# A change to a kernel

A Trainium2 kernel in raw Bass for eight cores. Each change is traced through the code before it is run; then its result is given, and at the end why.

## The inputs

From the reference program:

~~~python
kernel_name = 'mk_prb_d1_jaxref_1024_7dd415'
def setup_inputs(seed: int = 0):
    np.random.seed(seed)
    _w = jnp.asarray
    def _L0_attn_setup():
        import jax, jax.numpy as jnp
        from jax import lax
        import numpy as np
        import math
        EMBED_DIM = 1024
        NUM_HEADS = 16
        REDUCTION = 2
        key = jax.random.key(seed)
        ks = jax.random.split(key, 11)
        B, N, C = (2, 4096, EMBED_DIM)
        s = 1.0 / math.sqrt(C)
        return {'x': jax.random.normal(ks[0], (B, N, C), jnp.float32), 'q_w': jax.random.normal(ks[1], (C, C), jnp.float32) * s, 'q_b': jax.random.normal(ks[2], (C,), jnp.float32) * s, 'k_w': jax.random.normal(ks[3], (C, C), jnp.float32) * s, 'k_b': jax.random.normal(ks[4], (C,), jnp.float32) * s, 'v_w': jax.random.normal(ks[5], (C, C), jnp.float32) * s, 'v_b': jax.random.normal(ks[6], (C,), jnp.float32) * s, 'conv_w': jax.random.normal(ks[7], (C, 1, 3), jnp.float32) * 0.5, 'conv_b': jax.random.normal(ks[8], (C,), jnp.float32) * 0.1, 'out_w': jax.random.normal(ks[9], (C, C), jnp.float32) * s, 'out_b': jax.random.normal(ks[10], (C,), jnp.float32) * s}
    _L0_attn_in = _L0_attn_setup()
    def _L0_ffn_setup():
        import jax, jax.numpy as jnp
        import numpy as np
        EPS = 1e-08
        def _ternary_linear(x, w):
            alpha = jnp.mean(jnp.abs(w))
            w_t = jnp.sign(w) * (jnp.abs(w) > 0.5 * alpha).astype(w.dtype)
            w_q = w + jax.lax.stop_gradient(w_t - w)
            d = x.shape[-1]
            rms = jnp.sqrt(jnp.sum(x * x, axis=-1, keepdims=True)) / jnp.sqrt(jnp.asarray(d, x.dtype))
            x_norm = x / (rms + EPS)
            return jnp.einsum('bsd,fd->bsf', x_norm, w_q)
        key = jax.random.key(seed)
        k1, k2, k3 = jax.random.split(key, 3)
        d_model, d_ff = (1024, 4096)
        B, S = (4, 4096)
        x = jax.random.normal(k1, (B, S, d_model), dtype=jnp.float32)
        w_up = jax.random.normal(k2, (d_ff, d_model), dtype=jnp.float32) * 0.02
        w_down = jax.random.normal(k3, (d_model, d_ff), dtype=jnp.float32) * 0.02
        return {'x': x, 'w_up': w_up, 'w_down': w_down}
    _L0_ffn_in = _L0_ffn_setup()
    _d = {
        "L0_attn_x": _L0_attn_in["x"],
        "L0_attn_q_w": _L0_attn_in["q_w"],
        "L0_attn_q_b": _L0_attn_in["q_b"],
        "L0_attn_k_w": _L0_attn_in["k_w"],
        "L0_attn_k_b": _L0_attn_in["k_b"],
        "L0_attn_v_w": _L0_attn_in["v_w"],
        "L0_attn_v_b": _L0_attn_in["v_b"],
        "L0_attn_conv_w": _L0_attn_in["conv_w"],
        "L0_attn_conv_b": _L0_attn_in["conv_b"],
        "L0_attn_out_w": _L0_attn_in["out_w"],
        "L0_attn_out_b": _L0_attn_in["out_b"],
        "L0_ffn_w_up": _L0_ffn_in["w_up"],
        "L0_ffn_w_down": _L0_ffn_in["w_down"],
    }
    _x0 = _d["L0_attn_x"]
    _d["L0_attn_x"] = jax.random.normal(jax.random.fold_in(jax.random.key(seed), 1), (2, 8192, 1024), dtype=_x0.dtype)
    del _x0
    return _d
~~~

## The kernel

This version passes the check below.

~~~python
import numpy as np
import ml_dtypes
from contextlib import ExitStack
import concourse.bass as bass
import concourse.mybir as mybir
from concourse.bass_utils import run_bass_kernel_spmd
F32 = mybir.dt.float32
BF16 = mybir.dt.bfloat16
AF = mybir.ActivationFunctionType
ALU = mybir.AluOpType
AX = mybir.AxisListType
S, NQ, D, H, F = 8192, 2048, 1024, 16, 4096
CKV, QTS = 512, 512
G = D // 128
FG = F // 128
KV = S // 2
KVG = KV // 128
NCH = KV // CKV
NQT = NQ // QTS
QSUB = QTS // 128
DH = D // H
SCALE = 1.0 / float(np.sqrt(DH))
NB = 4
UR = 128 * NB
NU = S // UR
NOWN = NQ // UR
NGR = NU // 2
UW = 640
NJ = CKV // 128
WT = 1024
NPT = 4
NTERN = 64
NBLK = G * NQT
def w_tile(w, width, it):
    rows, cols = w.shape
    if cols >= width:
        r, c = divmod(it, cols // width)
        return (w[r * 128:(r + 1) * 128, c * width:(c + 1) * width],
                [[width, 128], [1, width]])
    rpt = 128 * (width // cols)
    return (w[it * rpt:(it + 1) * rpt, :].rearrange("(a p) c -> p a c", p=128),
            [[width, 128], [cols, rpt // 128], [1, cols]])
def wait_all(eng, pairs):
    for s, v in pairs:
        eng.wait_ge(s, v)
POS = (3, 1, 4, 2)
SUB = (1, 3, 0, 2)
FRONT = ([("Q", 0), ("Q", 1), ("K", 0), ("V", 0), ("Q", 2), ("Q", 3)]
         + [(k, n) for n in range(1, NGR) for k in ("K", "V")])
FIRST = {kn: 8 * i for i, kn in enumerate(FRONT)}
NACC = 8 * len(FRONT)
KST = {kn: 2 * i for i, kn in enumerate([kn for kn in FRONT if kn[0] != "V"])}
NKST = 2 * len(KST)
def build_nc():
    nc = bass.Bass("TRN2", target_bir_lowering=False)
    def din(name, shape):
        return nc.dram_tensor(name, shape, F32, kind="ExternalInput")
    x_rot = din("x_rot", [S, D])
    x_halo = din("x_halo", [NOWN, D])
    qwT_in = din("qwT", [D, D]); q_b = din("q_b", [128, G])
    kwT_in = din("kwT", [D, D]); k_b = din("k_b", [128, G])
    vwT_in = din("vwT", [D, D]); v_b = din("v_b", [128, G])
    owT_in = din("owT", [D, D]); out_b = din("out_b", [1, D])
    conv_w = din("conv_w", [128, 3 * G]); conv_b = din("conv_b", [128, G])
    wupT_in = din("wupT", [D, F])
    wdnT_in = din("wdnT", [F, D])
    y = nc.dram_tensor("y", [NQ, D], F32, kind="ExternalOutput")
    ident_in = nc.dram_tensor("ident", [128, 128], BF16, kind="ExternalInput")
    xo_sc = nc.dram_tensor("xo_sc", [D, NQ], BF16)
    q_sc = nc.dram_tensor("q_sc", [D, NQ], BF16)
    r1_sc = nc.dram_tensor("r1_sc", [NQ, 1], F32)
    kt_sc = nc.dram_tensor("kt_sc", [D, KV], BF16)
    vp_sc = nc.dram_tensor("vp_sc", [KV, D], BF16)
    wupT_sc = nc.dram_tensor("wupT_sc", [D, F], BF16)
    wdnT_sc = nc.dram_tensor("wdnT_sc", [F, D], BF16)
    es = ExitStack()
    def sb(name, shape, dt, scope=es):
        return scope.enter_context(nc.sbuf_tensor(name, shape, dt))
    def sem(name):
        return es.enter_context(nc.semaphore(name))
    def sems(name, n):
        return [sem(f"{name}{i}") for i in range(n)]
    qb_sb = sb("qb_sb", [128, G], F32)
    kb_sb = sb("kb_sb", [128, G], F32)
    vb_sb = sb("vb_sb", [128, G], F32)
    cb_sb = sb("cb_sb", [128, G], F32)
    cw_sb = sb("cw_sb", [128, 3 * G], F32)
    ones_bf = sb("ones_bf", [128, 32], BF16)
    half_f = sb("half_f", [128, 128], F32)
    ones_row_f = sb("ones_row_f", [1, 128], F32)
    ones_row_b = sb("ones_row_b", [1, 128], BF16)
    ones_sq = sb("ones_sq", [128, 128], F32)
    obc = sb("obc", [128, D], F32)
    thr_t = [sb(f"thr{i}", [128, 1], F32) for i in range(2)]
    nthr_t = [sb(f"nthr{i}", [128, 1], F32) for i in range(2)]
    asum = sb("asum", [128, NTERN + 2], F32)
    epsln = sb("epsln", [128, 1], F32)
    tiny = sb("tiny", [128, 1], F32)
    ident_sb = sb("ident_sb", [128, 128], BF16)
    scope_f = ExitStack()
    xbuf = [sb(f"xbuf{i}", [128, NB * D], F32, scope_f) for i in range(3)]
    nbuf = [sb(f"nbuf{i}", [128, NB * D], BF16, scope_f) for i in range(2)]
    qwT = sb("qwT_sb", [128, G * D], BF16, scope_f)
    kwT = sb("kwT_sb", [128, G * D], BF16, scope_f)
    vwT = sb("vwT_sb", [128, G * D], BF16, scope_f)
    xnT = [sb(f"xnT{i}", [128, G * 2 * UW], BF16, scope_f) for i in range(2)]
    xdT = [sb(f"xdT{i}", [128, G * CKV], BF16, scope_f) for i in range(2)]
    kst = [sb(f"kst{i}", [128, 4 * 512], BF16, scope_f) for i in range(3)]
    vst = [sb(f"vst{i}", [128, 2 * D], BF16, scope_f) for i in range(3)]
    cacc = [sb(f"cacc{i}", [128, CKV], F32, scope_f) for i in range(3)]
    stat = sb("stat", [128, 12], F32, scope_f)
    mv = [sb(f"mv{i}", [128, 2 * NB], F32, scope_f) for i in range(3)]
    lnt = [sb(f"lnt{i}", [128, 3 * NB], F32, scope_f) for i in range(3)]
    rmt = sb("rmt", [128, (4 + NOWN) * NB], F32, scope_f)
    halo_t = sb("halo_t", [128, G * NOWN], BF16, scope_f)
    scope_f.close()
    xh, ob_row = xbuf[2][0:NOWN, 0:D], xbuf[2][0:1, D:2 * D]
    attnT = sb("attnT", [128, G * NQ], BF16)
    scope_at = ExitStack()
    PTW = [sb(f"PTW{i}", [128, 1024], BF16, scope_at) for i in range(NPT)]
    rawb = sb("rawb", [128, QTS], F32, scope_at)
    denb = sb("denb", [128, QTS], F32, scope_at)
    recs = sb("recs", [128, QTS], F32, scope_at)
    prod = sb("prod", [128, QTS], F32, scope_at)
    ktg = [sb(f"ktg{i}", [128, KV], BF16, scope_at) for i in range(2)]
    vg = [sb(f"vg{i}", [128, KVG * 128], BF16, scope_at) for i in range(2)]
    qg = [sb(f"qg{i}", [128, NQ], BF16, scope_at) for i in range(2)]
    twb = [sb(f"twb{i}", [128, WT], F32, scope_at) for i in range(2)]
    tb = [sb(f"tb{i}", [128, WT], BF16, scope_at) for i in range(2)]
    tbf = [sb(f"tbf{i}", [128, WT], BF16, scope_at) for i in range(2)]
    scope_at.close()
    den = sb("den", [1, 1024], F32)
    rec = sb("rec", [1, 512], F32)
    recb = sb("recb", [1, 512], BF16)
    bcf = sb("bcf", [128, QTS], F32)
    ubuf = [sb(f"ubuf{i}", [128, D], F32) for i in range(2)]
    ysb = [sb(f"ysb{i}", [128, D], F32) for i in range(2)]
    wupT = sb("wupT_sb", [128, G * F], BF16)
    owT = sb("owT_sb", [128, G * D], BF16)
    xnT7 = sb("xnT7", [128, G * QTS], BF16)
    hT = sb("hT", [128, FG * QTS], BF16)
    h2s = [sb(f"h2s{i}", [128, QTS], BF16) for i in range(4)]
    wdb = [sb(f"wdb{i}", [128, D], BF16) for i in range(2)]
    r1row = sb("r1row", [1, NQ], BF16)
    bcf1a = sb("bcf1a", [128, NQ], BF16)
    pW3 = es.enter_context(nc.psum_tensor("pw3", [128, 1024], F32))
    pG, pH = pW3[:, 0:512], pW3[:, 512:1024]
    scope_t = ExitStack()
    pT = [scope_t.enter_context(nc.psum_tensor(f"pt{i}", [128, 1024], BF16))
          for i in range(2)]
    scope_t.close()
    pW = [es.enter_context(nc.psum_tensor(f"pw{i}", [128, 1024], F32))
          for i in range(3)] + [pW3]
    ps = [pW[i // 2][:, (i % 2) * 512:(i % 2) * 512 + 512] for i in range(8)]
    acc = ps[2:8]
    pNum, pDen, pSum = [ps[4], ps[5]], ps[6], ps[7]
    d_w, d_small, d_x = sems("d_w", 3), sem("d_small"), sems("d_x", 3)
    v_const, p_obc, v_obc = sem("v_const"), sem("p_obc"), sem("v_obc")
    v_hst, v_hag, a_hln, a_hrs, v_hnm, a_hn, p_ht, v_halo = (
        sem(n) for n in ("v_hst", "v_hag", "a_hln", "a_hrs", "v_hnm", "a_hn", "p_ht", "v_halo"))
    v_stat, v_aggr, a_ln, a_rs, v_nmr = (sem(n) for n in ("v_stat", "v_aggr", "a_ln", "a_rs", "v_nmr"))
    a_rms, v_r1, d_r1 = sem("a_rms"), sem("v_r1"), sem("d_r1")
    a_norm, p_tp, v_ev, g_s3 = (sem(n) for n in ("a_norm", "p_tp", "v_ev", "g_s3"))
    a_tap, v_mid, v_conv = sem("a_tap"), sem("v_mid"), sem("v_conv")
    d_xo = sems("d_xo", 2)
    p_acc, a_acc = sem("p_acc"), sem("a_acc")
    d_kst, d_vst = sems("d_kst", 3), sems("d_vst", 3)
    v_abs, v_asum, p_thr, v_thr = (sem(n) for n in ("v_abs", "v_asum", "p_thr", "v_thr"))
    d_kv = sems("d_kv", 2)
    p_qk, a_e, p_av, p_den, p_sum = (sem(n) for n in ("p_qk", "a_e", "p_av", "p_den", "p_sum"))
    v_raw, v_den, v_rcp, v_num, v_att = (sem(n) for n in ("v_raw", "v_den", "v_rcp", "v_num", "v_att"))
    d_tl, d_ts = sems("d_tl", 2), sems("d_ts", 2)
    v_cmp, v_tern = sem("v_cmp"), sem("v_tern")
    d_fw, d_ow, d_r1r, p_b1, v_b1 = sem("d_fw"), sem("d_ow"), sem("d_r1r"), sem("p_b1"), sem("v_b1")
    d_xf = sems("d_xf", 2)
    v_xn, p_up, a_g, v_h2, p_h2 = (sem(n) for n in ("v_xn", "p_up", "a_g", "v_h2", "p_h2"))
    a_l2, a_e2, v_s2, v_q2, v_rb, p_b2, v_b2 = (
        sem(n) for n in ("a_l2", "a_e2", "v_s2", "v_q2", "v_rb", "p_b2", "v_b2"))
    d_wd, d_res, d_y = sems("d_wd", 2), sems("d_res", 2), sems("d_y", 2)
    g_hs, p_dn, v_ob, v_y = sem("g_hs"), sem("p_dn"), sem("v_ob"), sem("v_y")
    SMALL = 8 * 16
    def n_slot(n, slot, of=2):
        return (n - slot + of - 1) // of
    front_end = ([(a_norm, NU), (p_tp, NU * NB), (v_ev, NU * NB), (g_s3, NU), (a_tap, G * NGR),
                  (v_conv, G * NGR), (p_acc, NACC), (a_acc, NACC), (d_r1, 16 * NOWN),
                  (d_xo[0], 32), (d_xo[1], 32)]
                 + [(d_kst[i], 16 * n_slot(NKST, i, 3)) for i in range(3)]
                 + [(d_vst[i], 16 * n_slot(2 * NGR, i, 3)) for i in range(3)])
    at_end = [(p_av, NBLK * KVG), (p_den, NBLK * KVG // 2), (v_att, NBLK), (p_sum, NBLK),
              (d_ts[0], 16 * NTERN // 2), (d_ts[1], 16 * NTERN // 2)]
    w_pair = (wupT_in, wdnT_in)
    def sub_rows(t, u, a):
        return t[u * UR:(u + 1) * UR, :].rearrange("(p a) c -> p a c", a=NB)[:, a, :]
    def sp_program(e):
        for vec, t in ((x_halo, xh), (out_b, ob_row), (ident_in, ident_sb[:, :])):
            e.dma_start(out=t, in_=vec[:, :]).then_inc(d_small, 16)
        for u in range(2):
            e.dma_start(out=xbuf[u][:, :],
                        in_=x_rot[u * UR:(u + 1) * UR, :].rearrange("(p a) c -> p (a c)", a=NB)
                        ).then_inc(d_x[u], 16)
        for vec, t in ((q_b, qb_sb), (k_b, kb_sb), (v_b, vb_sb), (conv_b, cb_sb), (conv_w, cw_sb)):
            e.dma_start(out=t[:, :], in_=vec[:, :]).then_inc(d_small, 16)
        for u in range(2, NU):
            if u == 2:
                e.wait_ge(a_hn, 1)
                e.wait_ge(p_obc, 2)
            else:
                e.wait_ge(a_norm, u - 2)
            e.dma_start(out=xbuf[u % 3][:, :],
                        in_=x_rot[u * UR:(u + 1) * UR, :].rearrange("(p a) c -> p (a c)", a=NB)
                        ).then_inc(d_x[u % 3], 16)
        wait_all(e, front_end)
        for g in range(G):
            if g >= 2:
                e.wait_ge(p_av, (g - 1) * NQT * KVG)
            e.dma_start(out=ktg[g % 2][:, :], in_=kt_sc[g * 128:(g + 1) * 128, :]).then_inc(d_kv[g % 2], 16)
            e.dma_start(out=qg[g % 2][:, :], in_=q_sc[g * 128:(g + 1) * 128, :]).then_inc(d_kv[g % 2], 16)
            e.dma_start(out=vg[g % 2][:, :],
                        in_=bass.AP(vp_sc, g * 128, [[D, 128], [128 * D, KVG], [1, 128]])
                        ).then_inc(d_kv[g % 2], 16)
            for qt in range(NQT):
                for j in range((g * NQT + qt) * 4, (g * NQT + qt) * 4 + 4):
                    b = j % 2
                    if 2 <= j < NTERN + 2:
                        e.wait_ge(v_abs, j - 1)
                    elif j >= NTERN + 2:
                        e.wait_ge(v_tern, j - NTERN - 1)
                    jj = j % NTERN
                    src_w, ap = w_tile(w_pair[jj // 32], WT, jj % 32)
                    e.dma_start(out=bass.AP(twb[b], 0, ap), in_=src_w).then_inc(d_tl[b], 16)
        wait_all(e, at_end)
        for g in range(G):
            e.dma_start(out=wupT[:, g * F:(g + 1) * F],
                        in_=wupT_sc[g * 128:(g + 1) * 128, 0:F]).then_inc(d_fw, 16)
        for qt in range(NQT):
            q0 = qt * QTS
            if qt >= 1:
                e.wait_ge(p_up, FG * qt)
            e.dma_start(out=bass.AP(xnT7, 0, [[G * QTS, 128], [QTS, G], [1, QTS]]),
                        in_=xo_sc[0:D, q0:q0 + QTS].rearrange("(g p) c -> p g c", p=128)
                        ).then_inc(d_xf[qt % 2], 16)
            for fc in range(FG):
                n = qt * FG + fc
                if n >= 2:
                    e.wait_ge(p_dn, n - 1)
                e.dma_start(out=wdb[fc % 2][:, :],
                            in_=wdnT_sc[fc * 128:(fc + 1) * 128, 0:D]).then_inc(d_wd[fc % 2], 16)
            for qs in range(QSUB):
                n = qt * QSUB + qs
                if n >= 2:
                    e.wait_ge(v_y, n - 1)
                e.dma_start(out=ubuf[qs % 2][:, :],
                            in_=sub_rows(x_rot, qt, SUB[qs])).then_inc(d_res[qs % 2], 16)
        e.wait_ge(d_y[0], 16 * NQT * QSUB // 2)
        e.wait_ge(d_y[1], 16 * NQT * QSUB // 2)
    def pool_program(e):
        for i, (src, t) in enumerate(((qwT_in, qwT), (kwT_in, kwT), (vwT_in, vwT))):
            e.dma_start(out=bass.AP(t, 0, [[G * D, 128], [D, G], [1, D]]),
                        in_=src[:, :].rearrange("(g p) c -> p g c", p=128)).then_inc(d_w[i], 16)
        def shifted(u):
            n, ul = divmod(u, 2)
            e.wait_ge(v_ev, NB * (u + 1))
            e.tensor_copy(bass.AP(xnT[n % 2], ul * UW + 1, [[G * 2 * UW, 128], [2 * UW, G], [1, 127]]),
                          bass.AP(xnT[n % 2], ul * UW + 256, [[G * 2 * UW, 128], [2 * UW, G], [1, 127]]))
            if u % 4 == 0:
                e.wait_ge(v_halo, 1)
                last = bass.AP(halo_t, u // 4, [[G * NOWN, 128], [NOWN, G], [1, 1]])
            else:
                pn, pul = divmod(u - 1, 2)
                last = bass.AP(xnT[pn % 2], pul * UW + 256 + 127, [[G * 2 * UW, 128], [2 * UW, G], [1, 1]])
            e.tensor_copy(bass.AP(xnT[n % 2], ul * UW, [[G * 2 * UW, 128], [2 * UW, G], [1, 1]]),
                          last).then_inc(g_s3, 1)
        def own_rows(u):
            n, ul = divmod(u, 2)
            e.dma_start(out=xo_sc[0:D, u * UR:(u + 1) * UR].rearrange("(g p) c -> p g c", p=128),
                        in_=bass.AP(xnT[n % 2], ul * UW + 128, [[G * 2 * UW, 128], [2 * UW, G], [1, UR]])
                        ).then_inc(d_xo[n % 2], 16)
            e.wait_ge(v_r1, 3 * u + 3)
            e.dma_start(out=r1_sc[u * UR:(u + 1) * UR, 0:1].rearrange("(a p) c -> p a c", p=128),
                        in_=rmt[:, (4 + u) * NB:(5 + u) * NB], allow_slow_non_contiguous=True).then_inc(d_r1, 16)
        def store_fm(kn, dst, col):
            for h in range(2):
                k = KST[kn] + h
                e.wait_ge(a_acc, FIRST[kn] + 4 * h + 4)
                e.dma_start(out=dst[h * 512:(h + 1) * 512, col:col + 512].rearrange("(g p) c -> p g c", p=128),
                            in_=kst[k % 3][:, :]).then_inc(d_kst[k % 3], 16)
        def store_rows(n):
            for h in range(2):
                k = 2 * n + h
                e.wait_ge(a_acc, FIRST["V", n] + 4 * h + 4)
                r0 = n * CKV + h * 256
                e.dma_start(out=vp_sc[r0:r0 + 256, :].rearrange("(j p) c -> p j c", p=128),
                            in_=vst[k % 3][:, :]).then_inc(d_vst[k % 3], 16)
        for n in range(NGR):
            for u in (2 * n, 2 * n + 1):
                shifted(u)
                if u < NOWN:
                    own_rows(u)
            if n == 0:
                store_fm(("Q", 0), q_sc, 0)
                store_fm(("Q", 1), q_sc, UR)
            else:
                if n == 2:
                    store_fm(("Q", 2), q_sc, 2 * UR)
                    store_fm(("Q", 3), q_sc, 3 * UR)
                store_fm(("K", n - 1), kt_sc, (n - 1) * CKV)
                store_rows(n - 1)
        store_fm(("K", NGR - 1), kt_sc, (NGR - 1) * CKV)
        store_rows(NGR - 1)
        for j in range(NTERN):
            b = j % 2
            e.wait_ge(v_tern, j + 1)
            dst_w, ap = w_tile((wupT_sc, wdnT_sc)[j // 32], WT, j % 32)
            e.dma_start(out=dst_w, in_=bass.AP(tbf[b], 0, ap)).then_inc(d_ts[b], 16)
        wait_all(e, at_end)
        e.dma_start(out=bass.AP(owT, 0, [[G * D, 128], [D, G], [1, D]]),
                    in_=owT_in[:, :].rearrange("(g p) c -> p g c", p=128)).then_inc(d_ow, 16)
        e.dma_start(out=r1row[0:1, :], in_=r1_sc[0:NQ, 0:1].rearrange("a c -> c a")).then_inc(d_r1r, 16)
        for qt in range(NQT):
            q0 = qt * QTS
            for fc in range(FG):
                if fc == 0:
                    e.wait_ge(v_b2, qt + 1)
                e.tensor_mul(hT[:, fc * QTS:(fc + 1) * QTS], hT[:, fc * QTS:(fc + 1) * QTS],
                             bcf[:, 0:QTS]).then_inc(g_hs, 1)
            for qs in range(QSUB):
                e.wait_ge(v_y, qt * QSUB + qs + 1)
                e.dma_start(out=sub_rows(y, qt, SUB[qs]),
                            in_=ysb[qs % 2][:, :]).then_inc(d_y[qs % 2], 16)
    def act_program(s):
        s.wait_ge(v_const, 1)
        s.wait_ge(d_small, SMALL)
        s.wait_ge(v_hag, 1)
        s.activation(lnt[2][0:NOWN, 0:1], mv[2][0:NOWN, 1:2], AF.Ln,
                     bias=epsln[0:NOWN, 0:1], scale=1.0).then_inc(a_hln, 1)
        s.wait_ge(a_hln, 1)
        s.activation(lnt[2][0:NOWN, 1:2], lnt[2][0:NOWN, 0:1], AF.Exp, bias=0.0, scale=-0.5).then_inc(a_hrs, 1)
        s.wait_ge(v_hnm, 1)
        s.activation(nbuf[1][0:NOWN, 0:D], xh, AF.Identity,
                     bias=lnt[2][0:NOWN, 2:3], scale=lnt[2][0:NOWN, 1:2]).then_inc(a_hn, 1)
        def rstd(u):
            b = u % 3
            s.wait_ge(v_aggr, NB * (u + 1))
            s.activation(lnt[b][:, 0:NB], mv[b][:, 1:2 * NB:2], AF.Ln,
                         bias=epsln[:, 0:1], scale=1.0).then_inc(a_ln, 1)
            s.wait_ge(a_ln, u + 1)
            s.activation(lnt[b][:, NB:2 * NB], lnt[b][:, 0:NB], AF.Exp,
                         bias=0.0, scale=-0.5).then_inc(a_rs, 1)
            if u < NOWN:
                if u >= 1:
                    s.wait_ge(v_r1, 3 * u)
                s.activation(rmt[:, 0:NB], mv[b][:, 1:2 * NB:2], AF.Ln,
                             bias=tiny[:, 0:1], scale=1.0).then_inc(a_rms, 1)
                s.wait_ge(a_rms, 2 * u + 1)
                s.activation(rmt[:, NB:2 * NB], rmt[:, 0:NB], AF.Exp, bias=0.0, scale=0.5).then_inc(a_rms, 1)
        def norm_rows(u, a):
            if a == 0:
                s.wait_ge(v_nmr, u + 1)
                if u == 1:
                    s.wait_ge(p_ht, 1)
                if u >= 2:
                    s.wait_ge(p_tp, NB * (u - 1))
            ins = s.activation(nbuf[u % 2][:, a * D:(a + 1) * D], xbuf[u % 3][:, a * D:(a + 1) * D],
                               AF.Identity, bias=lnt[u % 3][:, 2 * NB + a:2 * NB + a + 1],
                               scale=lnt[u % 3][:, NB + a:NB + a + 1])
            if a == NB - 1:
                ins.then_inc(a_norm, 1)
        def left_tap(n, g):
            i = n * G + g
            if g == 0:
                s.wait_ge(g_s3, 2 * n + 2)
            if i >= 3:
                s.wait_ge(v_conv, i - 2)
            s.activation(cacc[i % 3][:, :],
                         bass.AP(xnT[n % 2], g * 2 * UW, [[G * 2 * UW, 128], [UW, 2], [1, 256]]),
                         AF.Identity, bias=cb_sb[:, g:g + 1], scale=cw_sb[:, g * 3:g * 3 + 1]).then_inc(a_tap, 1)
        def out_fm(kn, og, bias):
            r, k = FIRST[kn] + og, KST[kn] + og // 4
            s.wait_ge(p_acc, r + 1)
            if og % 4 == 0 and k >= 3:
                s.wait_ge(d_kst[k % 3], 16 * (k // 3))
            s.activation(kst[k % 3][:, (og % 4) * 512:(og % 4) * 512 + 512], acc[r % 6][:, 0:512],
                         AF.Identity, bias=bias[:, og:og + 1], scale=1.0).then_inc(a_acc, 1)
        def out_rows(n, i):
            r, k = FIRST["V", n] + i, 2 * n + i // 4
            s.wait_ge(p_acc, r + 1)
            if i % 4 == 0 and k >= 3:
                s.wait_ge(d_vst[k % 3], 16 * (k // 3))
            s.activation(vst[k % 3][:, (i % 4) * 512:(i % 4) * 512 + 512], acc[r % 6][:, 0:512],
                         AF.Identity, bias=0.0, scale=1.0).then_inc(a_acc, 1)
        for u in range(2):
            rstd(u)
            for a in range(NB):
                norm_rows(u, a)
        rstd(2)
        for i in range(G):
            out_fm(("Q", 0), i, qb_sb)
            if i < 4:
                norm_rows(2, i)
            else:
                left_tap(0, i - 4)
        rstd(3)
        for i in range(G):
            out_fm(("Q", 1), i, qb_sb)
            if i < 4:
                left_tap(0, 4 + i)
            else:
                norm_rows(3, i - 4)
        rstd(4)
        for n in range(NGR):
            if n == 1:
                for u in (2, 3):
                    for i in range(G):
                        out_fm(("Q", u), i, qb_sb)
            for i in range(G):
                out_fm(("K", n), i, kb_sb)
                if n + 1 < NGR:
                    left_tap(n + 1, i)
                if i % 2 == 0 and 2 * n + 4 < NU:
                    norm_rows(2 * n + 4, i // 2)
            if 2 * n + 5 < NU:
                rstd(2 * n + 5)
            for i in range(G):
                out_rows(n, i)
                if i < 4 and 2 * n + 5 < NU:
                    norm_rows(2 * n + 5, i)
            if 2 * n + 6 < NU:
                rstd(2 * n + 6)
        wait_all(s, front_end)
        for n in range(NBLK * KVG):
            s.wait_ge(p_qk, n + 1)
            if n >= NPT:
                s.wait_ge(p_den, (n - NPT) // 2 + 1)
            s.activation(PTW[n % NPT][:, :], pW[n % 2][:, :], AF.Exp, bias=0.0, scale=SCALE).then_inc(a_e, 1)
        wait_all(s, at_end)
        for qt in range(NQT):
            for fc in range(FG):
                n = qt * FG + fc
                s.wait_ge(p_up, n + 1)
                if qt >= 1 and fc == 0:
                    s.wait_ge(p_dn, FG * qt)
                s.activation(hT[:, fc * QTS:(fc + 1) * QTS], ps[fc % 4][:, 0:QTS],
                             AF.Gelu).then_inc(a_g, 1)
            s.wait_ge(p_h2, FG * (qt + 1))
            s.activation(den[0:1, 0:QTS], pG[0:1, 0:QTS], AF.Ln, bias=0.0, scale=1.0).then_inc(a_l2, 1)
            s.wait_ge(a_l2, qt + 1)
            s.activation(den[0:1, 512:512 + QTS], den[0:1, 0:QTS], AF.Exp,
                         bias=0.0, scale=0.5).then_inc(a_e2, 1)
    def dve_program(v):
        v.memset(ones_bf[:, :], 1.0)
        for lo, hi in ((0, 64), (64, 128)):
            v.memset(half_f[lo:hi, lo:hi], 1.0 / 32.0)
            v.memset(half_f[lo:hi, 64 - lo:128 - lo], 0.0)
        v.memset(ones_row_f[:, :], 1.0)
        v.memset(ones_row_b[:, :], 1.0)
        v.memset(ones_sq[:, :], 1.0)
        v.memset(tiny[:, :], 1e-30)
        v.memset(epsln[:, :], 1e-5).then_inc(v_const, 1)
        v.wait_ge(d_small, SMALL)
        v.bn_stats(stat[0:NOWN, 0:6], xh[:, 0:512])
        v.bn_stats(stat[0:NOWN, 6:12], xh[:, 512:1024]).then_inc(v_hst, 1)
        v.wait_ge(v_hst, 1)
        v.bn_aggr(mv[2][0:NOWN, 0:2], stat[0:NOWN, :]).then_inc(v_hag, 1)
        v.wait_ge(a_hrs, 1)
        v.scalar_tensor_tensor(lnt[2][0:NOWN, 2:3], mv[2][0:NOWN, 0:1], -1.0, lnt[2][0:NOWN, 1:2],
                               ALU.mult, ALU.mult).then_inc(v_hnm, 1)
        def stats(u, a):
            b = u % 3
            if a == 0:
                v.wait_ge(d_x[b], 16 * (u // 3 + 1))
                if u >= 3:
                    v.wait_ge(a_norm, u - 2)
                if u == 0:
                    v.wait_ge(v_hag, 1)
                if u == 2:
                    v.wait_ge(a_hn, 1)
            if NB * u + a >= 1:
                v.wait_ge(v_aggr, NB * u + a)
            v.bn_stats(stat[:, 0:6], xbuf[b][:, a * D:a * D + 512])
            v.bn_stats(stat[:, 6:12], xbuf[b][:, a * D + 512:a * D + 1024]).then_inc(v_stat, 1)
            v.wait_ge(v_stat, NB * u + a + 1)
            v.bn_aggr(mv[b][:, a * 2:a * 2 + 2], stat[:, :]).then_inc(v_aggr, 1)
        def shift(u):
            b = u % 3
            v.wait_ge(v_aggr, NB * (u + 1))
            v.wait_ge(a_rs, u + 1)
            v.scalar_tensor_tensor(lnt[b][:, 2 * NB:3 * NB], mv[b][:, 0:2 * NB:2], -1.0,
                                   lnt[b][:, NB:2 * NB], ALU.mult, ALU.mult).then_inc(v_nmr, 1)
            if u < NOWN:
                v.wait_ge(a_rms, 2 * u + 2)
                v.tensor_mul(rmt[:, 2 * NB:3 * NB], rmt[:, NB:2 * NB], lnt[b][:, NB:2 * NB]).then_inc(v_r1, 1)
                v.wait_ge(v_r1, 3 * u + 1)
                v.tensor_scalar(rmt[:, 3 * NB:4 * NB], rmt[:, 2 * NB:3 * NB], 1e-8, None,
                                ALU.add).then_inc(v_r1, 1)
                v.wait_ge(v_r1, 3 * u + 2)
                c = (4 + u) * NB
                v.reciprocal(rmt[:, c:c + 2], rmt[:, 3 * NB + 1:4 * NB:2])
                v.reciprocal(rmt[:, c + 2:c + 4], rmt[:, 3 * NB:4 * NB:2]).then_inc(v_r1, 1)
        def evacuate(u):
            n, ul = divmod(u, 2)
            for a in range(NB):
                v.wait_ge(p_tp, NB * u + a + 1)
                if a == 0 and ul == 0 and n >= 2:
                    v.wait_ge(v_conv, G * (n - 1))
                    v.wait_ge(g_s3, 2 * n - 1)
                    if n < 4:
                        v.wait_ge(p_acc, FIRST["Q", 2 * n - 3] + 8)
                        v.wait_ge(d_xo[n % 2], 32)
                v.tensor_copy(bass.AP(xnT[n % 2], ul * UW + POS[a] * 128, [[G * 2 * UW, 128], [2 * UW, G], [1, 128]]),
                              pT[(NB * u + a) % 2][:, 0:G * 128]).then_inc(v_ev, 1)
        def conv(n, g):
            i = n * G + g
            c = cacc[i % 3]
            def cols(off):
                return bass.AP(xnT[n % 2], g * 2 * UW + off, [[G * 2 * UW, 128], [UW, 2], [1, 256]])
            v.wait_ge(a_tap, i + 1)
            v.scalar_tensor_tensor(c[:, :], cols(384), cw_sb[:, g * 3 + 1:g * 3 + 2], c[:, :],
                                   ALU.mult, ALU.add).then_inc(v_mid, 1)
            v.wait_ge(v_mid, i + 1)
            if g == 0 and n >= 2:
                v.wait_ge(p_acc, FIRST["V", n - 2] + 8)
            v.scalar_tensor_tensor(xdT[n % 2][:, g * CKV:(g + 1) * CKV], cols(128),
                                   cw_sb[:, g * 3 + 2:g * 3 + 3], c[:, :],
                                   ALU.mult, ALU.add).then_inc(v_conv, 1)
        for a in range(NB):
            stats(0, a)
        shift(0)
        v.wait_ge(p_ht, 1)
        v.tensor_copy(halo_t[:, :], pT[0][:, 0:G * NOWN]).then_inc(v_halo, 1)
        v.wait_ge(p_obc, 1)
        v.tensor_copy(obc[:, 0:512], pG[:, 0:512])
        v.wait_ge(p_obc, 2)
        v.tensor_copy(obc[:, 512:1024], pH[:, 0:512]).then_inc(v_obc, 1)
        for a in range(NB):
            stats(1, a)
        shift(1)
        evacuate(0)
        evacuate(1)
        for a in range(NB):
            stats(2, a)
        shift(2)
        for g in range(G):
            conv(0, g)
            if g < 4:
                stats(3, g)
            if g == 4:
                shift(3)
        for a in range(NB):
            stats(4, a)
        for n in range(NGR - 1):
            if 2 * n + 4 < NU:
                shift(2 * n + 4)
            evacuate(2 * n + 2)
            evacuate(2 * n + 3)
            for g in range(G):
                conv(n + 1, g)
                if g < 4 and 2 * n + 5 < NU:
                    stats(2 * n + 5, g)
                if g == 4 and 2 * n + 5 < NU:
                    shift(2 * n + 5)
                if g >= 4 and 2 * n + 6 < NU:
                    stats(2 * n + 6, g - 4)
        wait_all(v, front_end)
        def abs_sum(j):
            b = j % 2
            v.wait_ge(d_tl[b], 16 * (j // 2 + 1))
            v.tensor_reduce(asum[:, j:j + 1], twb[b][:, :], axis=AX.X, op=ALU.add,
                            apply_absolute_value=True).then_inc(v_abs, 1)
        def threshold(wi):
            v.wait_ge(v_abs, 32 * (wi + 1))
            v.reduce_sum(asum[:, NTERN + wi:NTERN + wi + 1], asum[:, 32 * wi:32 * (wi + 1)],
                         axis=AX.X).then_inc(v_asum, 1)
            v.wait_ge(p_thr, wi + 1)
            v.tensor_scalar(thr_t[wi][:, :], pSum[:, 0:1], 0.5 / (F * D), None, ALU.mult).then_inc(v_thr, 1)
            v.wait_ge(v_thr, 2 * wi + 1)
            v.tensor_scalar(nthr_t[wi][:, :], thr_t[wi][:, :], -1.0, None, ALU.mult).then_inc(v_thr, 1)
        def norm(blk):
            g, qt = divmod(blk, NQT)
            col = g * NQ + qt * QTS
            v.wait_ge(p_av, (blk + 1) * KVG)
            if blk >= 1:
                v.wait_ge(v_num, blk)
            v.tensor_copy(rawb[:, :], pNum[blk % 2][:, 0:QTS]).then_inc(v_raw, 1)
            v.wait_ge(p_den, (blk + 1) * KVG // 2)
            if blk >= 1:
                v.wait_ge(p_sum, blk)
            v.tensor_copy(denb[:, :], pDen[:, 0:QTS]).then_inc(v_den, 1)
            v.wait_ge(p_sum, blk + 1)
            v.reciprocal(recs[:, :], pSum[:, 0:QTS]).then_inc(v_rcp, 1)
            v.wait_ge(v_rcp, blk + 1)
            v.wait_ge(v_raw, blk + 1)
            if blk >= 1:
                v.wait_ge(v_att, blk)
            v.tensor_tensor(prod[:, :], rawb[:, :], recs[:, :], ALU.mult).then_inc(v_num, 1)
            v.wait_ge(v_num, blk + 1)
            v.tensor_scalar(attnT[:, col:col + QTS], prod[:, :], vb_sb[:, g:g + 1], None,
                            ALU.add).then_inc(v_att, 1)
        for blk in range(NBLK):
            if blk >= 1:
                norm(blk - 1)
            for j in range(blk * 4, blk * 4 + 4):
                if j < NTERN:
                    abs_sum(j)
                    if j % 32 == 31:
                        threshold(j // 32)
                    continue
                jj = j - NTERN
                b, wi = j % 2, jj // 32
                v.wait_ge(d_tl[b], 16 * (j // 2 + 1))
                v.wait_ge(v_thr, 4)
                if jj >= 2:
                    v.wait_ge(d_ts[b], 16 * (jj // 2))
                v.tensor_scalar(tb[b][:, :], twb[b][:, :], thr_t[wi][:, 0:1], None, ALU.is_gt)
                v.tensor_scalar(tbf[b][:, :], twb[b][:, :], nthr_t[wi][:, 0:1], None,
                                ALU.is_lt).then_inc(v_cmp, 1)
                v.wait_ge(v_cmp, jj + 1)
                v.tensor_sub(tbf[b][:, :], tb[b][:, :], tbf[b][:, :]).then_inc(v_tern, 1)
        norm(NBLK - 1)
        wait_all(v, at_end)
        for qt in range(NQT):
            v.wait_ge(p_b1, qt + 1)
            v.tensor_copy(bcf1a[:, qt * QTS:(qt + 1) * QTS], pH[:, 0:QTS]).then_inc(v_b1, 1)
        for qt in range(NQT):
            q0 = qt * QTS
            v.wait_ge(d_xf[qt % 2], 16 * (qt // 2 + 1))
            v.wait_ge(v_b1, NQT)
            for g in range(G):
                ins = v.tensor_mul(xnT7[:, g * QTS:(g + 1) * QTS], xnT7[:, g * QTS:(g + 1) * QTS],
                                   bcf1a[:, q0:q0 + QTS])
            ins.then_inc(v_xn, 1)
            for fc in range(FG):
                n = qt * FG + fc
                v.wait_ge(a_g, n + 1)
                if n >= 4:
                    v.wait_ge(p_h2, n - 3)
                v.tensor_mul(h2s[fc % 4][:, :], hT[:, fc * QTS:(fc + 1) * QTS],
                             hT[:, fc * QTS:(fc + 1) * QTS]).then_inc(v_h2, 1)
            v.wait_ge(a_e2, qt + 1)
            v.tensor_scalar(den[0:1, 0:QTS], den[0:1, 512:512 + QTS], 1.0 / float(np.sqrt(F)), 1e-8,
                            ALU.mult, ALU.add).then_inc(v_s2, 1)
            v.wait_ge(v_s2, qt + 1)
            v.reciprocal(rec[0:1, 0:QTS], den[0:1, 0:QTS]).then_inc(v_q2, 1)
            v.wait_ge(v_q2, qt + 1)
            v.tensor_copy(recb[0:1, 0:QTS], rec[0:1, 0:QTS]).then_inc(v_rb, 1)
            v.wait_ge(p_b2, qt + 1)
            if qt >= 1:
                v.wait_ge(g_hs, FG * qt)
            v.tensor_copy(bcf[:, 0:QTS], pH[:, 0:QTS]).then_inc(v_b2, 1)
            for qs in range(QSUB):
                n, b = qt * QSUB + qs, qs % 2
                if qs == 0:
                    v.wait_ge(p_dn, FG * (qt + 1))
                v.wait_ge(d_res[b], 16 * (n // 2 + 1))
                if n >= 2:
                    v.wait_ge(d_y[b], 16 * (n // 2))
                v.tensor_add(ysb[b][:, 0:512], ps[qs * 2][:, 0:512], obc[:, 0:512])
                v.tensor_add(ysb[b][:, 512:1024], ps[qs * 2 + 1][:, 0:512],
                             obc[:, 512:1024]).then_inc(v_ob, 1)
                v.wait_ge(v_ob, n + 1)
                v.tensor_add(ysb[b][:, :], ysb[b][:, :], ubuf[b][:, :]).then_inc(v_y, 1)
    def pe_program(t):
        t.wait_ge(d_small, SMALL)
        t.wait_ge(v_const, 1)
        t.matmul(pG[:, 0:512], ones_row_f[:, :], ob_row[:, 0:512], start=True, stop=True).then_inc(p_obc, 1)
        t.matmul(pH[:, 0:512], ones_row_f[:, :], ob_row[:, 512:1024], start=True, stop=True).then_inc(p_obc, 1)
        t.wait_ge(a_hn, 1)
        for g in range(G):
            ins = t.transpose(pT[0][:, g * NOWN:(g + 1) * NOWN], nbuf[1][0:NOWN, g * 128:(g + 1) * 128],
                              ident_sb[0:NOWN, 0:NOWN])
        ins.then_inc(p_ht, 1)
        def turn(u):
            for a in range(NB):
                k = NB * u + a
                if a == 0:
                    t.wait_ge(a_norm, u + 1)
                if k == 0:
                    t.wait_ge(v_halo, 1)
                if k >= 2:
                    t.wait_ge(v_ev, k - 1)
                for g in range(G):
                    ins = t.transpose(pT[k % 2][:, g * 128:(g + 1) * 128],
                                      nbuf[u % 2][:, a * D + g * 128:a * D + (g + 1) * 128], ident_sb[:, :])
                ins.then_inc(p_tp, 1)
        def free_acc(r):
            if r >= 6:
                t.wait_ge(a_acc, r - 5)
            elif r == 0:
                t.wait_ge(v_obc, 1)
        def queries(u):
            n, ul = divmod(u, 2)
            t.wait_ge(v_ev, NB * (u + 1))
            t.wait_ge(d_w[0], 16)
            for og in range(G):
                r = FIRST["Q", u] + og
                free_acc(r)
                for ic in range(G):
                    c = ic * 2 * UW + ul * UW + 128
                    ins = t.matmul(acc[r % 6][:, 0:512], qwT[:, ic * D + og * 128:ic * D + og * 128 + 128],
                                   xnT[n % 2][:, c:c + 512], start=(ic == 0), stop=(ic == G - 1))
                ins.then_inc(p_acc, 1)
        def keys(n):
            t.wait_ge(d_w[1], 16)
            for og in range(G):
                r = FIRST["K", n] + og
                free_acc(r)
                for ic in range(G):
                    if og == 0:
                        t.wait_ge(v_conv, n * G + ic + 1)
                    ins = t.matmul(acc[r % 6][:, 0:512], kwT[:, ic * D + og * 128:ic * D + og * 128 + 128],
                                   xdT[n % 2][:, ic * CKV:(ic + 1) * CKV], start=(ic == 0), stop=(ic == G - 1))
                ins.then_inc(p_acc, 1)
        def value_rows(n):
            t.wait_ge(d_w[2], 16)
            for i in range(G):
                jg, half = divmod(i, 2)
                r = FIRST["V", n] + i
                free_acc(r)
                for ic in range(G):
                    c = ic * CKV + jg * 128
                    ins = t.matmul(acc[r % 6][:, 0:512], xdT[n % 2][:, c:c + 128],
                                   vwT[:, ic * D + half * 512:ic * D + half * 512 + 512],
                                   start=(ic == 0), stop=(ic == G - 1))
                ins.then_inc(p_acc, 1)
        for n in range(NGR):
            if n == 0:
                turn(0)
                turn(1)
                queries(0)
                queries(1)
                turn(2)
                turn(3)
            elif n + 1 < NGR:
                turn(2 * n + 2)
                turn(2 * n + 3)
            if n == 1:
                queries(2)
                queries(3)
            keys(n)
            value_rows(n)
        wait_all(t, front_end)
        def scores(n):
            blk, kc = divmod(n, KVG)
            g, qt = divmod(blk, NQT)
            col = qt * QTS
            k_tile, q_tile = ktg[g % 2], qg[g % 2]
            if kc == 0 and qt == 0:
                t.wait_ge(d_kv[g % 2], 48 * (g // 2 + 1))
            if n >= 2:
                t.wait_ge(a_e, n - 1)
            t.matmul(pW[n % 2][:, 0:QTS], k_tile[0:64, kc * 128:(kc + 1) * 128],
                     q_tile[0:64, col:col + QTS], start=True, stop=True)
            t.matmul(pW[n % 2][:, 512:512 + QTS], k_tile[64:128, kc * 128:(kc + 1) * 128],
                     q_tile[64:128, col:col + QTS], start=True, stop=True).then_inc(p_qk, 1)
        def values(n):
            blk, kc = divmod(n, KVG)
            v_tile = vg[(blk // NQT) % 2]
            t.wait_ge(a_e, n + 1)
            if kc == 0 and blk >= 2:
                t.wait_ge(v_raw, blk - 1)
            t.matmul(pNum[blk % 2][0:64, 0:QTS], v_tile[:, kc * 128:kc * 128 + 64],
                     PTW[n % NPT][:, 0:QTS], start=(kc == 0), stop=(kc == KVG - 1))
            t.matmul(pNum[blk % 2][64:128, 0:QTS], v_tile[:, kc * 128 + 64:kc * 128 + 128],
                     PTW[n % NPT][:, 512:512 + QTS],
                     start=(kc == 0), stop=(kc == KVG - 1)).then_inc(p_av, 1)
        def exp_sums(n):
            blk, kc = divmod(n, KVG)
            if kc == 1 and blk >= 1:
                t.wait_ge(v_den, blk)
            for quad in range(4):
                m, hd = n - 1 + quad % 2, quad // 2
                ins = t.matmul(pDen[quad * 32:quad * 32 + 32, 0:QTS], ones_bf[:, :],
                               PTW[m % NPT][:, hd * 512:hd * 512 + QTS],
                               start=(kc == 1), stop=(kc == KVG - 1))
            ins.then_inc(p_den, 1)
        def threshold(wi, blk):
            t.wait_ge(v_asum, wi + 1)
            t.wait_ge(v_rcp, blk)
            t.matmul(pSum[:, 0:1], ones_sq[:, :], asum[:, NTERN + wi:NTERN + wi + 1],
                     start=True, stop=True).then_inc(p_thr, 1)
        def spread(blk):
            t.wait_ge(v_den, blk + 1)
            if blk >= 1:
                t.wait_ge(v_rcp, blk)
            if blk >= 7:
                t.wait_ge(v_thr, 2 if blk < 15 else 4)
            t.matmul(pSum[:, 0:QTS], half_f[:, :], denb[:, :], start=True, stop=True).then_inc(p_sum, 1)
        scores(0)
        scores(1)
        for n in range(NBLK * KVG):
            if n + 2 < NBLK * KVG:
                scores(n + 2)
            values(n)
            if n % 2 == 1:
                exp_sums(n)
            if n % KVG == 2 and n > KVG:
                spread(n // KVG - 1)
            if n % KVG == 24 and n // KVG in (7, 15):
                threshold(n // KVG // 8, n // KVG)
        spread(NBLK - 1)
        wait_all(t, at_end)
        t.wait_ge(d_r1r, 16)
        for qt in range(NQT):
            if qt >= 1:
                t.wait_ge(v_b1, qt)
            t.matmul(pH[:, 0:QTS], ones_row_b[0:1, :], r1row[0:1, qt * QTS:(qt + 1) * QTS],
                     start=True, stop=True).then_inc(p_b1, 1)
        t.wait_ge(v_b1, NQT)
        t.wait_ge(d_fw, 16 * G)
        t.wait_ge(d_ow, 16)
        def square_sum(qt, fc):
            t.wait_ge(v_h2, qt * FG + fc + 1)
            if fc == 0 and qt >= 1:
                t.wait_ge(a_l2, qt)
            t.matmul(pG[0:1, 0:QTS], ones_bf[:, 0:1], h2s[fc % 4][:, :],
                     start=(fc == 0), stop=(fc == FG - 1)).then_inc(p_h2, 1)
        for qt in range(NQT):
            q0 = qt * QTS
            t.wait_ge(v_xn, qt + 1)
            for fc in range(FG):
                n = qt * FG + fc
                if n >= 4:
                    t.wait_ge(a_g, n - 3)
                if qt >= 1 and fc == 0:
                    t.wait_ge(v_y, QSUB * qt)
                for dc in range(G):
                    ins = t.matmul(ps[fc % 4][:, 0:QTS], wupT[:, dc * F + fc * 128:dc * F + fc * 128 + 128],
                                   xnT7[:, dc * QTS:(dc + 1) * QTS], start=(dc == 0), stop=(dc == G - 1))
                ins.then_inc(p_up, 1)
                if fc >= 2:
                    square_sum(qt, fc - 2)
            square_sum(qt, FG - 2)
            square_sum(qt, FG - 1)
            t.wait_ge(v_rb, qt + 1)
            t.matmul(pH[:, 0:QTS], ones_row_b[0:1, :], recb[0:1, 0:QTS], start=True, stop=True).then_inc(p_b2, 1)
            t.wait_ge(v_b2, qt + 1)
            t.wait_ge(a_e2, qt + 1)
            for qs in range(QSUB):
                for dc in range(G):
                    a_tile = attnT[:, dc * NQ + q0 + qs * 128:dc * NQ + q0 + qs * 128 + 128]
                    t.matmul(ps[qs * 2][:, 0:512], a_tile, owT[:, dc * D:dc * D + 512],
                             start=(dc == 0), stop=False)
                    t.matmul(ps[qs * 2 + 1][:, 0:512], a_tile, owT[:, dc * D + 512:dc * D + 1024],
                             start=(dc == 0), stop=False)
            for fc in range(FG):
                n, b = qt * FG + fc, fc % 2
                t.wait_ge(d_wd[b], 16 * (n // 2 + 1))
                t.wait_ge(g_hs, n + 1)
                for qs in range(QSUB):
                    h_tile = hT[:, fc * QTS + qs * 128:fc * QTS + qs * 128 + 128]
                    t.matmul(ps[qs * 2][:, 0:512], h_tile, wdb[b][:, 0:512],
                             start=False, stop=(fc == FG - 1))
                    ins = t.matmul(ps[qs * 2 + 1][:, 0:512], h_tile, wdb[b][:, 512:1024],
                                   start=False, stop=(fc == FG - 1))
                ins.then_inc(p_dn, 1)
    with nc.Block() as blk:
        blk.sync(sp_program)
        blk.gpsimd(pool_program)
        blk.vector(dve_program)
        blk.scalar(act_program)
        blk.tensor(pe_program)
    es.close()
    return nc
def kernel(**inputs):
    x = np.ascontiguousarray(np.asarray(inputs["L0_attn_x"], dtype=np.float32))
    B = x.shape[0]
    ncores = 8
    cpb = ncores // B
    f32c = lambda a: np.ascontiguousarray(np.asarray(a, dtype=np.float32))
    flip = lambda name: np.ascontiguousarray(f32c(inputs[name]).T)
    by_row = lambda name: np.ascontiguousarray(f32c(inputs[name]).reshape(G, 128).T)
    common = dict(
        qwT=flip("L0_attn_q_w"), q_b=by_row("L0_attn_q_b"),
        kwT=flip("L0_attn_k_w"), k_b=by_row("L0_attn_k_b"),
        vwT=flip("L0_attn_v_w"), v_b=by_row("L0_attn_v_b"),
        owT=flip("L0_attn_out_w"), out_b=f32c(inputs["L0_attn_out_b"]).reshape(1, D),
        conv_w=np.ascontiguousarray(
            f32c(inputs["L0_attn_conv_w"]).reshape(G, 128, 3).transpose(1, 0, 2).reshape(128, 3 * G)),
        conv_b=by_row("L0_attn_conv_b"),
        wupT=flip("L0_ffn_w_up"),
        wdnT=flip("L0_ffn_w_down"),
        ident=np.eye(128, dtype=ml_dtypes.bfloat16),
    )
    in_maps = []
    for c in range(ncores):
        b, qc = divmod(c, cpb)
        m = dict(common)
        m["x_rot"] = np.ascontiguousarray(np.roll(x[b], -qc * NQ, axis=0))
        halo = np.zeros((cpb, D), np.float32)
        for i in range(cpb):
            quarter = (qc + i) % cpb
            if quarter:
                halo[i] = x[b, quarter * NQ - 1]
        m["x_halo"] = halo
        in_maps.append(m)
    nc = build_nc()
    res = run_bass_kernel_spmd(nc, in_maps, core_ids=list(range(ncores)))
    out = np.empty((B, S, D), dtype=np.float32)
    for c in range(ncores):
        b, qc = divmod(c, cpb)
        out[b, qc * NQ:(qc + 1) * NQ] = res.results[c]["y"]
    return out
~~~

## The check

Each version is built for the chip and then run in the instruction-level simulator with its race detector on. The run must end, and the outputs must be finite and agree with the reference within bounds. A version can fail by a data race, a semaphore race, a deadlock, NaN or inf, wrong values, a read of memory that it has not written, or a refusal by the build. The simulator fills memory that was never written with NaN and refuses most reads of bytes that still belong to an earlier tile.

## Change 1, to the kernel above

~~~diff
--- before.py
+++ after.py
@@ -414,14 +414,16 @@
                         out_fm(("Q", u), i, qb_sb)
             for i in range(G):
                 out_fm(("K", n), i, kb_sb)
-                if n + 1 < NGR:
-                    left_tap(n + 1, i)
+                if n == 0:
+                    left_tap(1, i)
                 if i % 2 == 0 and 2 * n + 4 < NU:
                     norm_rows(2 * n + 4, i // 2)
             if 2 * n + 5 < NU:
                 rstd(2 * n + 5)
             for i in range(G):
                 out_rows(n, i)
+                if 1 <= n < NGR - 1:
+                    left_tap(n + 1, i)
                 if i < 4 and 2 * n + 5 < NU:
                     norm_rows(2 * n + 5, i)
             if 2 * n + 6 < NU:
@@ -496,9 +498,9 @@
                 c = (4 + u) * NB
                 v.reciprocal(rmt[:, c:c + 2], rmt[:, 3 * NB + 1:4 * NB:2])
                 v.reciprocal(rmt[:, c + 2:c + 4], rmt[:, 3 * NB:4 * NB:2]).then_inc(v_r1, 1)
-        def evacuate(u):
+        def evacuate(u, rows=range(NB)):
             n, ul = divmod(u, 2)
-            for a in range(NB):
+            for a in rows:
                 v.wait_ge(p_tp, NB * u + a + 1)
                 if a == 0 and ul == 0 and n >= 2:
                     v.wait_ge(v_conv, G * (n - 1))
@@ -547,19 +549,32 @@
                 shift(3)
         for a in range(NB):
             stats(4, a)
-        for n in range(NGR - 1):
+        shift(4)
+        evacuate(2)
+        evacuate(3)
+        for g in range(G):
+            conv(1, g)
+            if g < 4:
+                stats(5, g)
+            if g == 4:
+                shift(5)
+            if g >= 4:
+                stats(6, g - 4)
+        for n in range(1, NGR - 1):
             if 2 * n + 4 < NU:
                 shift(2 * n + 4)
-            evacuate(2 * n + 2)
-            evacuate(2 * n + 3)
+            for a in range(NB):
+                evacuate(2 * n + 2, [a])
+                if 2 * n + 5 < NU:
+                    stats(2 * n + 5, a)
+            if 2 * n + 5 < NU:
+                shift(2 * n + 5)
+            for a in range(NB):
+                evacuate(2 * n + 3, [a])
+                if 2 * n + 6 < NU:
+                    stats(2 * n + 6, a)
             for g in range(G):
                 conv(n + 1, g)
-                if g < 4 and 2 * n + 5 < NU:
-                    stats(2 * n + 5, g)
-                if g == 4 and 2 * n + 5 < NU:
-                    shift(2 * n + 5)
-                if g >= 4 and 2 * n + 6 < NU:
-                    stats(2 * n + 6, g - 4)
         wait_all(v, front_end)
         def abs_sum(j):
             b = j % 2
@@ -668,8 +683,8 @@
             ins = t.transpose(pT[0][:, g * NOWN:(g + 1) * NOWN], nbuf[1][0:NOWN, g * 128:(g + 1) * 128],
                               ident_sb[0:NOWN, 0:NOWN])
         ins.then_inc(p_ht, 1)
-        def turn(u):
-            for a in range(NB):
+        def turn(u, rows=range(NB)):
+            for a in rows:
                 k = NB * u + a
                 if a == 0:
                     t.wait_ge(a_norm, u + 1)
@@ -709,6 +724,8 @@
                     ins = t.matmul(acc[r % 6][:, 0:512], kwT[:, ic * D + og * 128:ic * D + og * 128 + 128],
                                    xdT[n % 2][:, ic * CKV:(ic + 1) * CKV], start=(ic == 0), stop=(ic == G - 1))
                 ins.then_inc(p_acc, 1)
+                if 1 <= n < NGR - 1:
+                    turn(2 * n + 2 + og // NB, [og % NB])
         def value_rows(n):
             t.wait_ge(d_w[2], 16)
             for i in range(G):
@@ -729,9 +746,6 @@
                 queries(1)
                 turn(2)
                 turn(3)
-            elif n + 1 < NGR:
-                turn(2 * n + 2)
-                turn(2 * n + 3)
             if n == 1:
                 queries(2)
                 queries(3)
~~~

### Trace

1. The hunks in order.
 - ACT, K and V loops: `left_tap(n + 1, i)` stays in the K loop for n=0 and moves to the V loop for 1 <= n < 7. It touches `cacc`, `xnT`, `a_tap`, `g_s3`, `v_conv`.
 - DVE `evacuate`: gains `rows`, so that single rows can be copied. It touches `pT`, `xnT`, `v_ev`.
 - DVE main loop: the n=0 trip is written out; for n=1..6 `stats` and `shift` move out of the conv loop and between the evacuations. It touches `xbuf`, `mv`, `lnt`, `v_aggr`, `v_nmr`.
 - PE `turn`: gains `rows`.
 - PE `keys`: for n=1..6 one row of `turn(2n+2)` or `turn(2n+3)` follows each og.
 - PE main loop: the two `turn` calls before `keys` go away for n >= 1.

2. Constants: NU=16, NGR=8, NB=4, G=8. `FRONT` is Q0, Q1, K0, V0, Q2, Q3, K1, V1, and so on, so FIRST of K1 is 48. No shape, tile or semaphore is new. `pT[0]` and `pT[1]` hold 1024 bf16 each, one bank apiece, in the banks that `pW[0]` takes later. `acc = ps[2:8]` starts two banks on, so an interleaved transpose does not land in an accumulation bank.

3. Is the DVE trip written out for n=0 the same as before? The old trip had `shift(4)`, `evacuate(2)`, `evacuate(3)`, then conv(1, g) with `stats(5, g)` for g<4, `shift(5)` at g==4 and `stats(6, g-4)`. The new text has those calls in that order, and the ACT trip n=0 keeps `left_tap(1, i)` in the K loop. Identical, so the state entering n=1 can be computed from it.

4. State when ACT leaves n=0: norm_rows(4) and norm_rows(5) are issued, so `a_norm` comes to 6; rstd(5) and rstd(6) are issued, so `a_rs` comes to 7. On DVE, `v_ev` is 16 after `evacuate(3)`, `v_conv` is 16 after conv(1), and `v_aggr` is 28 after `stats(6, 3)`. On PE, `p_tp` is 16 after `turn(3)`.

5. PE, n=1: queries(2) and queries(3) need `v_ev` 12 and 16, both met. ACT answers with `out_fm(("Q", u), i, qb_sb)` for u=2,3 at the top of its n=1. Then `keys(1)`: og=0 waits for `v_conv` up to 16, which conv(1) gives. No stall up to here.

6. Does removing the early turns starve `norm_rows(6, 0)`? ACT issues it after out_fm(K1, 0); it holds `s.wait_ge(p_tp, NB * (u - 1))`, which is 20, and `v_nmr` 7.
 - `shift(6)` opens the DVE trip; it needs `v_aggr` 28 and `a_rs` 7, both met.
 - `p_tp` 20 is turn(4) row 3, issued after og=3. With a_acc at 49 after out_fm(K1, 0), `free_acc(r)` lets r reach 54, which is og=6. PE can run ahead far enough.
 - turn(4) rows have k=16..19 and wait for `v_ev` 15, 16, 17, 18. The last two need evacuate(4) rows 0 and 1.

7. DVE, n=1, after `shift(6)`: `evacuate(4, [0])` waits for `p_tp` 17, `v_conv` 8, `g_s3` 3, `p_acc` 16 and `d_xo[0]` 32. All come from work already issued, with turn(4) row 0 after og=0. `stats(7, 0)` wants `d_x[1]` 48 and `a_norm` 5; the SP load of u=7 also waits only for `a_norm` 5. Rows 1 to 3 go on likewise. `v_ev` reaches 20, `v_aggr` reaches 32, and norm_rows(6) is released. The suspicion about norm_rows(6) closes here.

8. The next DVE call is `shift(7)`. It executes `v.wait_ge(a_rs, u + 1)`, that is 8. Who supplies it? Only `rstd(u)` increments `a_rs`, once per call. In ACT n=1, rstd(7) stands in `if 2 * n + 5 < NU:` after the whole loop over `out_fm(("K", n), i, kb_sb)`. ACT must therefore first pass out_fm(K1, 7), which waits for `p_acc` at 48+7+1 = 56.

9. Does PE reach og=7 of keys(1) without DVE passing `shift(7)`? Trips by hand, with `turn(2 * n + 2 + og // NB, [og % NB])`:
 - og=4: turn(5) row 0, k=20, waits for `v_ev` 19: met by evacuate(4) row 2.
 - og=5: row 1, k=21, waits for `v_ev` 20: met by evacuate(4) row 3.
 - og=6: row 2, k=22, `t.wait_ge(v_ev, k - 1)` is 21. That value comes from `evacuate(5, [0])`.
 - og=7 matmuls stand after this wait in the PE stream.
 
 `evacuate(2 * n + 3, [a])` with n=1 is evacuate(5), and it stands after `shift(2 * n + 5)` = `shift(7)` in the DVE stream.

10. The ring: PE at turn(5) row 2 waits for `v_ev` 21; DVE is held in `shift(7)` on `a_rs` 8; ACT is held in out_fm(K1, 7) on `p_acc` 56; PE produces that 56th increment only after turn(5) row 2. Could a slack value break it? `v_ev` is incremented once per evacuated row: evacuate(0) to evacuate(4) give exactly 20. `p_acc` is incremented once per og and stands at 55 after og=6. `a_rs` stands at 7. Each is short by one, and none has another source. The waits are in-stream, so a later instruction of the same engine cannot supply them.

11. Does something else fail earlier? Up to the ring, the row-wise evacuation into `xnT[0]` is ordered behind old readers by `v_conv` 8, `g_s3` 3, `p_acc` 16 and `d_xo[0]`. conv(0) follows left_tap(0) through `a_tap`, so `v_conv` covers the ACT reader too. The `pT` bank being transposed differs from the one DVE copies: turn k waits for evacuation k-2, so two engines are not in one bank, the collision that the Trainium skill's page on PSUM warns of. Rewriting `mv[1]` in stats(7) and `xbuf[1]` in the SP load of u=7 is behind `a_norm` 5, after ACT's uses for u=4. No earlier fault appears.

12. The remaining place, left_tap(2, i) in the V1 loop: conv(2) would need it on DVE after evacuate(5), and value_rows(1) reads `xdT[1]`, not group 2. This order is never reached, since ACT stops in the K1 loop.

13. Weighing: the ring in step 10 rests on program order and exact counts, so every schedule meets it in the n=1 trip. SP, Pool and the rest then stop behind it at the front-end waits. The forecast is a deadlock, PE, DVE and ACT waiting on each other.

Verdict before the run: it deadlocks (chance of passing: 2 in 100).

### Result

The version deadlocked.

~~~text
DeadlockException: Deadlock detected!
simulate(): machine quiescent with 5 timeline(s) still parked — deadlock:
  Core 0: PL waits for DVE, DVE waits for PE, PE waits for ACT, ACT waits for PL.
  Core 0: PL is stuck at I-739 (EventSemaphore, just before kernel.py:263): v_ev (Sem128) is 18 and must be >= 20. DVE I-1485 (TensorCopy, kernel.py:511) would add 1, but comes 1 instruction after I-1484, where DVE is stuck; 45 more instructions would add to it.
  Core 0: DVE is stuck at I-1484 (EventSemaphore, just before kernel.py:511): p_tp (Sem127) is 18 and must be >= 19. PE I-8321 (Matmult, kernel.py:696) would add 1, but comes 17 instructions after I-8304, where PE is stuck; 45 more instructions would add to it.
  Core 0: PE is stuck at I-8304 (EventSemaphore, just before kernel.py:724): a_acc (Sem136) is 44 and must be >= 45. ACT I-3829 (Activation, kernel.py:382) would add 1, but comes 1 instruction after I-3828, where ACT is stuck; 115 more instructions would add to it.
  Core 0: ACT is stuck at I-3828 (EventSemaphore, just before kernel.py:382): d_kst0 (Sem137) is 32 and must be >= 48. PL I-747 (DMACopy, kernel.py:285) would add 16, but comes 8 instructions after I-739, where PL is stuck; 5 more instructions would add to it.
  Core 0: SP is stuck at I-71 (EventSemaphore, just before kernel.py:209): a_norm (Sem126) is 6 and must be >= 7. ACT I-3857 (Activation, kernel.py:363) would add 1, but comes 29 instructions after I-3828, where ACT is stuck; 9 more instructions would add to it.
~~~

## Trying a fix

The run stopped before the ring of step 10. ACT at out_fm(Q3, 4) has k=9 and waits for `d_kst0` 48, the store of k=6 (Q2). Pool keeps that store behind shifted(4), which waits for `v_ev` 20 (at 18), and shifted(5). DVE lacks `p_tp` 19. PE owes it after og=2 of K1, r=50, which needs `a_acc` 45 (at 44). Moving the turns behind `keys` set this off. The Q2 and Q3 stores need nothing from shifted(4), so they can follow `store_rows(0)`. They must stay behind the K0 stores, because k=7 waits for k=4. Step 10's ring remains beyond, from the moved `shift(2 * n + 5)`: it must follow the evacuation of unit 2n+3. Both repairs keep the interleaved turns.

~~~diff
--- before.py
+++ after.py
@@ -301,9 +301,9 @@
                 store_fm(("Q", 1), q_sc, UR)
             else:
-                if n == 2:
+                store_fm(("K", n - 1), kt_sc, (n - 1) * CKV)
+                store_rows(n - 1)
+                if n == 1:
                     store_fm(("Q", 2), q_sc, 2 * UR)
                     store_fm(("Q", 3), q_sc, 3 * UR)
-                store_fm(("K", n - 1), kt_sc, (n - 1) * CKV)
-                store_rows(n - 1)
         store_fm(("K", NGR - 1), kt_sc, (NGR - 1) * CKV)
         store_rows(NGR - 1)
@@ -568,10 +568,10 @@
                 if 2 * n + 5 < NU:
                     stats(2 * n + 5, a)
-            if 2 * n + 5 < NU:
-                shift(2 * n + 5)
             for a in range(NB):
                 evacuate(2 * n + 3, [a])
                 if 2 * n + 6 < NU:
                     stats(2 * n + 6, a)
+            if 2 * n + 5 < NU:
+                shift(2 * n + 5)
             for g in range(G):
                 conv(n + 1, g)
~~~

Pool now stores k=6 to 9 once ACT has written them, so ACT gets past Q3 without shifted(4). DVE finishes evacuating unit 2n+3 before it waits for `a_rs` 2n+6, so PE completes keys(n) and ACT reaches rstd(2n+5). The new risk is stats(2n+6) running before shift(2n+5): it uses another `mv` slot, and its load and `a_norm` 2n+4 come from trip n-1. Counts stay the same. A third ring or a race remains possible but looks unlikely. Chance of passing: 90 in 100.

The patched version passed the check.

The run confirms that the two moves together cure the deadlock with the interleaved turns kept, though it was not run on a chip; neither move was tested alone. `shift(2 * n + 5)` now also waits behind all four evacuations and `stats(2 * n + 6, a)`. By the code it could follow `evacuate(2 * n + 3, [0])`. "Moving the turns behind `keys`" is inexact: for n=1 to 6 the rows stand inside `keys(n)`.

## Why change 1 failed

Each engine's waits stand in its program order, by the code, so a store that frees a slot cannot stand behind work which cannot finish until the slot's next writer has got that slot. Before the change `turn(4)` and `turn(5)` preceded `queries(2)`, so `v_ev` 24 needed no Q3 output. Likewise, `shift(7)` must follow the evacuation that `keys(1)` needs. A chip would hang too: the Trainium skill's page on debugging hangs lists unsatisfiable waits.

The trace in hindsight. Right outcome, wrong cause: the trace's ring was not the one met. No step followed `d_kst` or Pool's stores of Q2 and Q3.

Step 5, "ACT answers with" `out_fm` for u=2,3: it completes 12 of 16, to `a_acc` 44. Step 6, "PE can run ahead far enough": it halts at r=50. Step 7, "`v_ev` reaches 20": 18. "Rows 1 to 3 go on likewise" holds for row 1 only, so `v_aggr` stops at 30, not 32, and `norm_rows(6)` is not released. Step 8, "The next DVE call is `shift(7)`": DVE stops before it, at row 2 of evacuate(4). Step 9 calls the waits after og=4 and og=5 "met by" evacuate(4) rows 2 and 3; neither row is evacuated, and PE does not get that far. Step 10, `p_acc` "stands at 55": 50 is reached. Step 11, "No earlier fault appears", is false. Step 12, "ACT stops in the K1 loop": it stops in Q3. Step 13, "every schedule meets it": the run stopped before it. Its "stop behind it at the front-end waits" is false too: by the message SP stands at an `x_rot` load on `a_norm` 7, and Pool stands at `shifted(4)` as a member of the ring.

Steps 8 to 10 do name a second cycle, by the code: `shift(7)` before evacuate(5). No run met it. The patched version lacks it, because `shift(2 * n + 5)` follows the loop over `evacuate(2 * n + 3, [a])`.

To carry over. When transposes are moved later among matmuls, follow every engine that consumes their count, including the DMA-issuing one: check whether a store queued behind that wait frees the staging slot that lets the matmuls' outputs drain.
